# A change to a kernel

A Trainium2 kernel in Tile for eight cores. Each change is traced through the code before it is run; then its result is given, and at the end why.

## The inputs

From the reference program:

~~~python
kernel_name = 'mk_seq_postln_d1_jaxref_r8_444841'
~~~

The reference program's inputs, by name, type and shape, before any split over the cores:

~~~text
L0_attn_x: bfloat16 [4, 1024, 128]
L0_attn_log_A_diag: bfloat16 [128, 16]
L0_attn_B_w: bfloat16 [16, 128]
L0_attn_C_w: bfloat16 [128, 16]
L0_attn_D_vec: bfloat16 [128]
L0_ffn_ln1_w: bfloat16 [128]
L0_ffn_ln1_b: bfloat16 [128]
L0_ffn_ln2_w: bfloat16 [128]
L0_ffn_ln2_b: bfloat16 [128]
L0_ffn_conv_w: bfloat16 [128, 1, 3]
L0_ffn_attn_w: bfloat16 [128, 384]
L0_ffn_proj_w: bfloat16 [128, 128]
L0_ffn_router_w: bfloat16 [128, 4]
L0_ffn_expert_wv: bfloat16 [4, 128, 1024]
L0_ffn_expert_proj: bfloat16 [4, 512, 128]
~~~

## The kernel

This version passes the check below.

~~~python
import numpy as np
import concourse.bass as bass
import concourse.tile as tile
from concourse import mybir
F32 = mybir.dt.float32
BF = mybir.dt.bfloat16
ALU = mybir.AluOpType
ACTF = mybir.ActivationFunctionType
AX = mybir.AxisListType
EPS = 1e-5
FULL = 31.9
S8 = float(1.0 / np.sqrt(8.0))
def input_shard_spec():
    return {"L0_attn_x": (("core_a", "core_b"), None, None)}
def _tables():
    p = np.arange(128)
    ident = np.eye(128, dtype=np.float32)
    l = np.arange(8)
    j = p // 16
    negpow = np.where(l[None] >= j[:, None], -(l[None] - j[:, None]), -1e30).astype(np.float32)
    wscale = -(7 - j)[:, None].astype(np.float32)
    d16 = (p[:, None] % 16 == np.arange(16)[None]).astype(np.float32)
    negl = -np.broadcast_to(l[None] + 1.0, (128, 8)).astype(np.float32)
    d8 = (p[:, None] // 16 == np.arange(8)[None]).astype(np.float32)
    cst = np.concatenate([negpow, wscale, d16, negl, d8], 1).astype(np.float32)
    inv = 1.0 / 10000.0 ** (np.arange(0, 8, 2, dtype=np.float64) / 8)
    inv = np.concatenate([inv, inv])
    def rope(t):
        fr = t[..., None] * inv
        return [np.cos(fr).reshape(128, -1), np.sin(fr).reshape(128, -1)]
    ck = rope(p[:, None] + 128 * np.arange(8)[None])
    u = np.arange(64)
    dyn = []
    for par in (0, 1):
        msk = np.where(p[:, None] <= 2 * u[None] + par, 3e38, 0.0)
        dyn.append(np.concatenate([msk] + rope(256 * np.arange(4)[None] + 2 * p[:, None] + par) + ck, 1))
    return cst, np.stack(dyn).reshape(256, -1).astype(np.float32)
def body(tc, ins, outs, dbg=None):
    nc = tc.nc
    cst_np, dyn_np = _tables()
    V, A, G, T, S = nc.vector, nc.scalar, nc.gpsimd, nc.tensor, nc.sync
    x_in = ins["L0_attn_x"]
    out = outs[0]
    pid = nc.partition_id()
    par = pid % 2
    with (
        tc.tile_pool(name="cst", bufs=1) as cp,
        tc.tile_pool(name="work", bufs=2) as wp,
        tc.tile_pool(name="pt", bufs=6) as ppool,
        tc.tile_pool(name="big", bufs=2, space=bass.MemoryType.PSUM) as bigp,
        tc.tile_pool(name="acc", bufs=1, space=bass.MemoryType.PSUM) as accp,
        tc.tile_pool(name="mid", bufs=3, space=bass.MemoryType.PSUM) as midp,
    ):
        def sb(name, shape, dt=F32):
            return cp.tile(shape, dt, name=name)
        def big(name):
            return bigp.tile([128, 1024], F32, name=name, tag="big")
        def mid(name, dt=F32):
            return midp.tile([128, 512 if dt == F32 else 1024], dt, name=name, tag="mid")
        sched = tc.manual_schedule()
        sched.__enter__()
        dma = lambda q, dst, src: q.dma_start(out=dst, in_=src)
        xt = sb("xt", [128, 1024], BF)
        lA = sb("lA", [128, 16], BF)
        Cw = sb("Cw", [128, 16], BF)
        rows = sb("rows", [48, 128], BF)
        rows2 = sb("rows2", [3, 128], BF)
        cst = sb("cst", [128, cst_np.shape[1]])
        convw = sb("convw", [128, 3], BF)
        wqkv = sb("wqkv", [128, 384], BF)
        dyn = sb("dyn", [128, dyn_np.shape[1]])
        projw = sb("projw", [128, 128], BF)
        rtw = sb("rtw", [128, 4], BF)
        ln2wb = sb("ln2wb", [128, 256], BF)
        wv = sb("wv", [128, 4, 1024], BF)
        ep = sb("ep", [128, 4, 4, 128], BF)
        dyn_d = nc.inline_tensor(dyn_np, name="dyn_t")
        fold16 = lambda t: t.flatten().rearrange("(g r) -> g r", g=16)
        dma(S, xt[:], x_in[0].rearrange("(c l) d -> c (l d)", l=8))
        dma(A, lA[:], ins["L0_attn_log_A_diag"][:, :])
        dma(S, rows[0:16, :], ins["L0_attn_B_w"][:, :])
        dma(A, cst[:], nc.inline_tensor(cst_np, name="cst_t")[:, :])
        dma(S, rows[16:32, :], fold16(ins["L0_attn_log_A_diag"][:, :]))
        dma(S, rows[32:48, :], fold16(ins["L0_attn_C_w"][:, :]))
        dma(A, Cw[:], ins["L0_attn_C_w"][:, :])
        dma(S, rows2[0:1, :], ins["L0_attn_D_vec"][:].unsqueeze(0))
        dma(S, rows2[1:2, :], ins["L0_ffn_ln1_w"][:].unsqueeze(0))
        dma(S, rows2[2:3, :], ins["L0_ffn_ln1_b"][:].unsqueeze(0))
        dma(S, convw[:], ins["L0_ffn_conv_w"][:, 0, :])
        dma(S, wqkv[:], ins["L0_ffn_attn_w"][:, :])
        dma(S, dyn[:], dyn_d[bass.ds(par * 128, 128), :])
        dma(S, projw[:], ins["L0_ffn_proj_w"][:, :])
        dma(S, rtw[:], ins["L0_ffn_router_w"][:, :])
        dma(S, ln2wb[:, 0:128], ins["L0_ffn_ln2_w"][:].partition_broadcast(128))
        dma(S, ln2wb[:, 128:256], ins["L0_ffn_ln2_b"][:].partition_broadcast(128))
        dma(S, wv[:], ins["L0_ffn_expert_wv"][:, :, :].rearrange("e c f -> c e f"))
        for e in range(4):
            dma(S, ep[:, :, e, :], ins["L0_ffn_expert_proj"][e].rearrange("(t f) c -> f t c", t=4))
        o = [0]
        def take(n):
            r = cst[:, o[0]:o[0] + n]
            o[0] += n
            return r
        negpow, wscale, d16, negl, d8 = take(8), take(1), take(16), take(8), take(8)
        ident_t = sb("ident", [128, 128])
        ident = ident_t[:]
        G.memset(ident, 0.0)
        G.affine_select(out=ident, in_=ident, compare_op=ALU.not_equal, fill=1.0, base=0, pattern=[[-1, 128]], channel_multiplier=1)
        identb = sb("identb", [128, 128], BF)
        warm = sb("warm", [128, 512], BF)
        V.memset(warm[:], 0.0)
        Zb = sb("Zb", [128, 240], BF)
        V.memset(Zb[:], 0.0)
        Bz = sb("Bz", [128, 129])
        V.memset(Bz[:, 0:1], 0.0)
        dec = sb("dec", [128, 16, 128])
        V.memset(dec[:, :, 0:1], 0.0)
        hT = sb("hT", [128, 1026])
        V.memset(hT[:, 0:2], 0.0)
        Vst = sb("Vst", [128, 8, 16, 32], BF)
        V.memset(Vst[:, :, :, 16:32], 1.0)
        V.tensor_copy(out=identb[:], in_=ident)
        epsc = sb("epsc", [128, 2])
        G.memset(epsc[:, 0:1], -0.5)
        heat = accp.tile([128, 512], F32, name="heat", tag="O")
        def warmup(n, w=512):
            for _ in range(n):
                T.matmul(heat[:, 0:w], warm[:, 0:128], warm[:, 0:w], start=True, stop=True)
        warmup(5)
        rep = sb("rep", [128, 2, 8, 16], BF)
        V.tensor_copy(out=rep[:, 0], in_=lA[:].unsqueeze(1).to_broadcast([128, 8, 16]))
        G.tensor_copy(out=rep[:, 1], in_=Cw[:].unsqueeze(1).to_broadcast([128, 8, 16]))
        XT = sb("XT", [128, 8, 128], BF)
        ec_ps = mid("ec_ps", BF)
        xTv = [big("xT%d" % h)[:, 0:512].bitcast(BF) for h in range(2)]
        def xt_half(h):
            for l in range(4):
                T.transpose(xTv[h][:, l * 128:(l + 1) * 128], xt[:, (4 * h + l) * 128:(4 * h + l + 1) * 128], identb[:])
            V.tensor_copy(out=XT[:, 4 * h:4 * h + 4].rearrange("p a b -> p (a b)"), in_=xTv[h][:, 0:512])
        xt_half(0)
        warmup(1, 128)
        T.transpose(ec_ps[:, 0:128], rep[:, 0].rearrange("p a b -> p (a b)"), identb[:])
        xt_half(1)
        warmup(1, 256)
        pt_ps = mid("pt_ps", BF)
        T.transpose(pt_ps[:, 0:48], rows[:], identb[0:48, 0:48])
        ET = sb("ET", [128, 128])
        A.activation(ET[:], ec_ps[:, 0:128], ACTF.Exp)
        Gf = sb("Gf", [128, 128])
        A.activation(Gf[:], ET[:], ACTF.Exp, scale=wscale)
        W = sb("W", [128, 128, 16])
        def make_w(q):
            V.tensor_tensor(out=W[:, 32 * q:32 * q + 32], in0=Gf[:, 32 * q:32 * q + 32].unsqueeze(2).to_broadcast([128, 32, 16]),
                            in1=d16.unsqueeze(1).to_broadcast([128, 32, 16]), op=ALU.mult)
        V.tensor_copy(out=Zb[:, 112:128], in_=pt_ps[:, 0:16])
        make_w(0)
        P32 = sb("P32", [128, 32])
        A.copy(out=P32[:], in_=pt_ps[:, 16:48])
        E2 = sb("E2", [128, 16])
        A.activation(E2[:], P32[:, 0:16], ACTF.Exp)
        C2 = P32[:, 16:32]
        A8 = sb("A8", [128, 16])
        A.activation(A8[:], E2[:], ACTF.Exp, scale=-8.0)
        bt_ps = mid("bt_ps")
        warmup(1, 256)
        for j in range(8):
            T.matmul(bt_ps[:, 0:128], Zb[:, 112 - 16 * j:240 - 16 * j], XT[:, j], start=(j == 0), stop=(j == 7))
        warmup(1)
        def make_dec(q):
            A.copy(out=dec[:, 4 * q:4 * q + 4, 1:128], in_=A8[:, 4 * q:4 * q + 4].unsqueeze(2).to_broadcast([128, 4, 127]))
        A.copy(out=Bz[:, 1:129], in_=bt_ps[:, 0:128])
        Bt, Bs = Bz[:, 1:129], Bz[:, 0:128]
        make_dec(0)
        make_w(1)
        make_w(2)
        make_w(3)
        T.transpose(ec_ps[:, 128:256], rep[:, 1].rearrange("p a b -> p (a b)"), identb[:])
        T.transpose(pt_ps[:, 64:67], rows2[:], identb[0:3, 0:3])
        P3 = sb("P3", [128, 3])
        A.copy(out=P3[:], in_=pt_ps[:, 64:67])
        lw1, lb1 = P3[:, 1:2], P3[:, 2:3]
        CT = sb("CT", [128, 128])
        A.copy(out=CT[:], in_=ec_ps[:, 128:256])
        a2 = sb("a2", [128, 16, 8])
        G.tensor_tensor(out=a2[:], in0=E2[:].unsqueeze(2).to_broadcast([128, 16, 8]),
                        in1=negl.unsqueeze(1).to_broadcast([128, 16, 8]), op=ALU.mult)
        D1 = sb("D1", [128, 1])
        G.tensor_scalar(out=D1[:], in0=P3[:, 0:1], scalar1=1.0, scalar2=None, op0=ALU.add)
        dgf = sb("dgf", [128, 128])
        G.tensor_scalar(out=dgf[:], in0=ident, scalar1=D1[:], scalar2=None, op0=ALU.mult)
        dg = sb("dg", [128, 2, 128], BF)
        G.tensor_copy(out=dg[:, 0], in_=dgf[:])
        G.tensor_sub(out=dg[:, 1], in0=dgf[:], in1=dg[:, 0])
        A.activation(a2[:], a2[:], ACTF.Exp)
        G.tensor_tensor(out=a2[:], in0=a2[:], in1=C2.unsqueeze(2).to_broadcast([128, 16, 8]), op=ALU.mult)
        CA = sb("CA", [128, 16, 8, 8])
        def make_ca(h):
            G.tensor_tensor(out=CA[:, 8 * h:8 * h + 8].rearrange("p g l d -> p (g l) d"),
                            in0=a2[:, 8 * h:8 * h + 8].rearrange("p g l -> p (g l)").unsqueeze(2).to_broadcast([128, 64, 8]),
                            in1=d8.unsqueeze(1).to_broadcast([128, 64, 8]), op=ALU.mult)
        M = sb("M", [128, 8, 128])
        def make_m(l0):
            for l in range(l0, l0 + 4):
                A.activation(M[:, l], ET[:], ACTF.Exp, scale=negpow[:, l:l + 1])
            G.tensor_tensor(out=M[:, l0:l0 + 4], in0=M[:, l0:l0 + 4], in1=CT[:].unsqueeze(1).to_broadcast([128, 4, 128]), op=ALU.mult)
        make_dec(1)
        make_m(0)
        make_dec(2)
        make_ca(0)
        make_m(4)
        make_dec(3)
        make_ca(1)
        hc = sb("hc", [128, 1024])
        hcb = sb("hcb", [128, 2, 1024], BF)
        hcq = sb("hcq", [128, 4, 2, 128], BF)
        wkv = sb("wkv", [128, 384], BF)
        wq = sb("wq", [128, 256], BF)
        wq4 = wqkv[:].rearrange("d (k h t f) -> d k h t f", k=3, h=16, t=2)
        G.tensor_copy(out=wkv[:, 0:128], in_=wqkv[:, 128:256])
        G.tensor_copy(out=wkv[:, 256:384], in_=wqkv[:, 256:384])
        G.tensor_copy(out=wq[:, 0:128], in_=wqkv[:, 0:128])
        for k, dst in ((0, wq[:, 128:256]), (1, wkv[:, 128:256])):
            dv = dst.rearrange("d (h t f) -> d h t f", h=16, t=2)
            G.tensor_scalar(out=dv[:, :, 0, :], in0=wq4[:, k, :, 1, :], scalar1=-1.0, scalar2=None, op0=ALU.mult)
            G.tensor_copy(out=dv[:, :, 1, :], in_=wq4[:, k, :, 0, :])
        Kst = sb("Kst", [128, 4, 1024], BF)
        Qst = sb("Qst", [128, 4, 512], BF)
        XKs = []
        for i in range(2):
            XK = sb("XK%d" % i, [128, 3, 16, 32], BF)
            G.memset(XK[:, 0:2, :, 24:32], 1.0)
            G.memset(XK[:, 2, :, 24:32], 0.0)
            XKs.append(XK)
        Xm = sb("Xm", [128, 16, 32], BF)
        mq = sb("mq", [128, 2, 128])
        ones = sb("ones", [128, 128], BF)
        G.memset(ones[:], 1.0 / 256.0)
        convf = sb("convf", [128, 3])
        G.tensor_copy(out=convf[:], in_=convw[:])
        maskb = sb("maskb", [128, 128], BF)
        G.tensor_copy(out=maskb[:].rearrange("p (t u) -> p t u", t=2), in_=dyn[:, 0:64].unsqueeze(1).to_broadcast([128, 2, 64]))
        cosk, sink = dyn[:, 128:192], dyn[:, 192:256]
        mk2 = sb("mk2", [128, 16])
        ck4 = cosk.rearrange("p (t d) -> p t d", d=8)
        sk4 = sink.rearrange("p (t d) -> p t d", d=8)
        cq4 = dyn[:, 64:96].rearrange("p (a d) -> p a d", d=8)
        sq4 = dyn[:, 96:128].rearrange("p (a d) -> p a d", d=8)
        projf = sb("projf", [128, 128])
        G.tensor_copy(out=projf[:], in_=projw[:])
        rtf = sb("rtf", [128, 4])
        G.tensor_copy(out=rtf[:], in_=rtw[:])
        ln2f = sb("ln2f", [128, 256])
        G.tensor_copy(out=ln2f[:], in_=ln2wb[:])
        PD = []
        for i in range(6):
            t = sb("PD%d" % i, [128, 2, 512], BF)
            zv = t[:].rearrange("p b (h c) -> p (b h) c", h=2)
            G.memset(zv[:, :, 0:64] if i < 3 else t[:, :, 0:64], 0.0)
            PD.append(t)
        H = sb("H", [128, 16, 128])
        yb = [big("y%d" % b) for b in range(2)]
        yv = [yb[b][:, 0:512].rearrange("p (g l d) -> p g l d", g=8, l=8) for b in range(2)]
        M4 = M[:].rearrange("p l (g d) -> p g l d", d=8)
        U = []
        def ustep(q):
            U.append(mid("U%d" % q))
            for k in range(4):
                g = 4 * q + k
                T.matmul(U[q][:, k * 128:(k + 1) * 128], W[:, g * 8:(g + 1) * 8, :].rearrange("p a b -> p (a b)"), Bs, start=True, stop=True)
            V.tensor_tensor_scan(out=H[:, 4 * q:4 * q + 4].rearrange("p a b -> p (a b)"),
                                 data0=dec[:, 4 * q:4 * q + 4].rearrange("p a b -> p (a b)"),
                                 data1=U[q][:], initial=0.0, op0=ALU.mult, op1=ALU.add)
        def hca(q):
            for g in range(4 * q, 4 * q + 4):
                T.matmul(yb[g // 8][:, g % 8 * 64:g % 8 * 64 + 64], H[:, g], CA[:, g].rearrange("p l d -> p (l d)"), start=False, stop=False, skip_group_check=True)
        def skip(b):
            for l in range(8):
                for h in range(2):
                    T.matmul(yv[b][:, :, l, :], XT[:, l], dg[:, h, 64 * b:64 * b + 64], start=(l == 0 and h == 0), stop=False, skip_group_check=True)
        def inchunk(b):
            for l0 in (0, 4):
                T.matmul(yv[b][:, :, l0:l0 + 4, :], Bt, M4[:, 8 * b:8 * b + 8, l0:l0 + 4, :], start=False, stop=(l0 == 4), skip_group_check=True)
        ustep(0)
        ustep(1)
        ustep(2)
        ustep(3)
        skip(0)
        skip(1)
        hca(0)
        hca(1)
        inchunk(0)
        hca(2)
        hca(3)
        inchunk(1)
        warmup(15)
        st = sb("st", [128, 8, 2, 6])
        mv = sb("mv", [128, 8, 2])
        ysb = sb("ysb", [128, 16, 8, 8])
        tab = sb("tab", [128, 2])
        A.activation(tab[:, 0:1], epsc[:, 0:1], ACTF.Square)
        A.activation(tab[:, 1:2], tab[:, 0:1], ACTF.Sqrt)
        for l in range(8):
            V.bn_stats(out=st[:, l, 0], in_=yv[0][:, :, l, :])
        A.copy(out=ysb[:, 0:8].rearrange("p g l d -> p (g l d)"), in_=yb[0][:, 0:512])
        for l in range(8):
            V.bn_stats(out=st[:, l, 1], in_=yv[1][:, :, l, :])
        A.copy(out=ysb[:, 8:16].rearrange("p g l d -> p (g l d)"), in_=yb[1][:, 0:512])
        for l in range(8):
            V.bn_aggr(out=mv[:, l], in_=st[:, l])
        var = sb("var", [128, 2, 8])
        V.tensor_scalar(out=var[:, 0], in0=mv[:, :, 1], scalar1=1.0 + EPS, scalar2=EPS * EPS, op0=ALU.mult, op1=ALU.add)
        V.tensor_scalar(out=var[:, 1], in0=mv[:, :, 1], scalar1=EPS, scalar2=None, op0=ALU.add)
        r = sb("r", [128, 2, 8])
        A.activation(r[:], var[:], ACTF.Sqrt)
        V.reciprocal(out=r[:], in_=r[:])
        mr = sb("mr", [128, 2, 8])
        V.scalar_tensor_tensor(out=mr[:], in0=r[:], scalar=-1.0, in1=mv[:, :, 0].unsqueeze(1).to_broadcast([128, 2, 8]), op0=ALU.mult, op1=ALU.mult)
        h1 = sb("h1", [128, 8, 128])
        ysl = lambda l: ysb[:, :, l, :]
        hd8 = lambda ap: ap.rearrange("p (g d) -> p g d", d=8)
        for l in range(8):
            if l in (1, 4, 6):
                A.activation(hd8(h1[:, l]), ysl(l), ACTF.Identity, scale=r[:, 0, l:l + 1], bias=mr[:, 0, l:l + 1])
            else:
                V.tensor_scalar(out=hd8(h1[:, l]), in0=ysl(l), scalar1=mv[:, l, 0:1], scalar2=r[:, 0, l:l + 1], op0=ALU.subtract, op1=ALU.mult)
        A.activation(tab[:, 1:2], tab[:, 0:1], ACTF.Exp)
        tp = [mid("tp%d" % h) for h in range(2)]
        for l in range(8):
            T.transpose(tp[l // 4][:, l % 4 * 128:l % 4 * 128 + 128], h1[:, l], ident)
        warmup(9)
        hTv = hT[:, 2:1026].rearrange("d (c l) -> d l c", l=8)
        def evac(a):
            c = slice(32 * a, 32 * a + 32)
            for h in range(2):
                dst, src = hTv[:, 4 * h:4 * h + 4, c], tp[h][:].rearrange("d (l c) -> d l c", l=4)[:, :, c]
                if a == 0:
                    V.tensor_scalar(out=dst, in0=src, scalar1=lw1, scalar2=lb1, op0=ALU.mult, op1=ALU.add)
                else:
                    A.activation(dst, src, ACTF.Identity, scale=lw1, bias=lb1)
        for a in range(4):
            evac(a)
        x1 = sb("x1", [128, 8, 128])
        x1q = sb("x1q", [128, 4, 128])
        x1p = x1[:].rearrange("c (l p) d -> c l p d", p=2)
        def residual(ls):
            for l in ls:
                A.activation(hd8(x1[:, l]), ysl(l), ACTF.Identity, scale=r[:, 1, l:l + 1], bias=mr[:, 1, l:l + 1])
        def residual_out():
            for a in range(4):
                S.dma_start(out=x1q[:, a, :], in_=x1p[32 * a:32 * a + 32, :, bass.ds(par, 1), :])
        free = [3]
        def need(k):
            while free[0] < k:
                yield
            free[0] -= k
        def prep(a):
            s0, s1 = a * 256, a * 256 + 256
            fast = a == 0
            nm = "_%d" % a
            def wt(name, shape, dt=F32):
                return wp.tile(shape, dt, name=name + nm, tag=name)
            if fast:
                V.tensor_scalar(out=hc[:, s0:s1], in0=hT[:, s0:s1], scalar1=convf[:, 0:1], scalar2=None, op0=ALU.mult)
                for t in (1, 2):
                    V.scalar_tensor_tensor(out=hc[:, s0:s1], in0=hT[:, s0 + t:s1 + t], scalar=convf[:, t:t + 1], in1=hc[:, s0:s1], op0=ALU.mult, op1=ALU.add)
                V.tensor_copy(out=hcb[:, 0, s0:s1], in_=hc[:, s0:s1])
                V.tensor_sub(out=hcb[:, 1, s0:s1], in0=hc[:, s0:s1], in1=hcb[:, 0, s0:s1])
            else:
                A.activation(hc[:, s0:s1], hT[:, s0:s1], ACTF.Copy, scale=convf[:, 0:1])
                yield
                for t in (1, 2):
                    V.scalar_tensor_tensor(out=hc[:, s0:s1], in0=hT[:, s0 + t:s1 + t], scalar=convf[:, t:t + 1], in1=hc[:, s0:s1], op0=ALU.mult, op1=ALU.add)
                yield
                A.copy(out=hcb[:, 0, s0:s1], in_=hc[:, s0:s1])
                G.tensor_sub(out=hcb[:, 1, s0:s1], in0=hc[:, s0:s1], in1=hcb[:, 0, s0:s1])
                yield
                yield
            V.tensor_copy(out=hcq[:, a], in_=hcb[:, :, s0:s1].rearrange("d e (r p) -> d e r p", p=2)[:, :, :, bass.ds(par, 1)])
            yield from need(2)
            KQ = [mid("KQ%d_%d" % (a, t)) for t in range(2)]
            for t in range(2):
                for e in range(2):
                    T.matmul(KQ[t][:, 0:384], hcb[:, e, s0 + t * 128:s0 + t * 128 + 128], wkv[:], start=(e == 0), stop=(e == 1))
                for e in range(2):
                    T.matmul(KQ[t][:, 384:512], hcq[:, a, e], wq[:, t * 128:t * 128 + 128], start=(e == 0), stop=(e == 1), skip_group_check=True)
            yield
            XK = XKs[a % 2]
            t1 = wt("t1", [128, 2, 16, 8])
            t2 = wt("t2", [128, 2, 16, 8])
            kf = wt("kf", [128, 3, 16, 8])
            u1 = wt("u1", [128, 16, 8])
            u2 = wt("u2", [128, 16, 8])
            sq = wt("sq", [128, 3, 128])
            n2 = wt("n2", [128, 16])
            hd = lambda ap: ap.rearrange("p (h d) -> p h d", d=8)
            bc = lambda ap: ap.unsqueeze(1).to_broadcast([128, 16, 8])
            vv = [hd(KQ[b][:, 256:384]) for b in range(2)]
            def from_dve(b):
                V.tensor_tensor(out=t1[:, b], in0=hd(KQ[b][:, 0:128]), in1=bc(ck4[:, 2 * a + b]), op=ALU.mult)
                V.tensor_tensor(out=t2[:, b], in0=hd(KQ[b][:, 128:256]), in1=bc(sk4[:, 2 * a + b]), op=ALU.mult)
                V.tensor_tensor(out=(u1, u2)[b][:], in0=hd(KQ[b][:, 384:512]), in1=bc((cq4, sq4)[b][:, a]), op=ALU.mult)
            def from_act(b):
                if fast:
                    A.activation(sq[:, b], KQ[b][:, 0:128], ACTF.Square)
                A.copy(out=Vst[:, 2 * a + b, :, 0:8], in_=vv[b])
                if b == 0:
                    A.activation(sq[:, 2], KQ[0][:, 384:512], ACTF.Square)
            if fast:
                residual(range(0, 4))
            from_dve(0)
            from_act(1)
            from_dve(1)
            from_act(0)
            (V if fast else G).tensor_add(out=kf[:, 0:2], in0=t1[:], in1=t2[:])
            G.tensor_add(out=kf[:, 2], in0=u1[:], in1=u2[:])
            kf2 = kf[:, 0:2].rearrange("p b h d -> p (b h) d")
            XK2 = XK[:, 0:2].rearrange("p b h r -> p (b h) r")
            if fast:
                n2k = sb("n2k", [128, 2, 16], BF)
                with nc.allow_low_precision("the softmax shift need not be exact"):
                    V.tensor_reduce(out=n2k[:], in_=sq[:, 0:2].rearrange("p b (h d) -> p b h d", d=8), axis=AX.X, op=ALU.add)
                yield from need(1)
                kp = mid("kp")
                warmup(5)
                T.matmul(kp[:, 0:16], ones[:], n2k[:, 0], start=True, stop=False)
                T.matmul(kp[:, 0:16], ones[:], n2k[:, 1], start=False, stop=True)
            V.tensor_reduce(out=n2[:], in_=hd(sq[:, 2]), axis=AX.X, op=ALU.add)
            if not fast:
                for b in range(2):
                    V.tensor_sub(out=Vst[:, 2 * a + b, :, 8:16], in0=vv[b], in1=Vst[:, 2 * a + b, :, 0:8])
                free[0] += 2
                yield
            A.copy(out=XK2[:, :, 0:24].rearrange("p x (s d) -> p x s d", d=8)[:, :, 0:3:2], in_=kf2.unsqueeze(2).to_broadcast([128, 32, 2, 8]))
            qdst, qsrc = XK[:, 2, :, 0:16].rearrange("p h (s d) -> p h s d", d=8), kf[:, 2].unsqueeze(2).to_broadcast([128, 16, 2, 8])
            if fast:
                G.tensor_copy(out=qdst, in_=qsrc)
            else:
                A.copy(out=qdst, in_=qsrc)
            if not fast:
                yield
            (V if fast else G).tensor_sub(out=XK2[:, :, 8:16], in0=kf2, in1=XK2[:, :, 0:8])
            G.tensor_sub(out=XK[:, 2, :, 16:24], in0=kf[:, 2], in1=XK[:, 2, :, 0:8])
            if fast:
                V.tensor_copy(out=mk2[:], in_=kp[:, 0:16])
                free[0] += 1
            if fast:
                residual(range(4, 8))
                residual_out()
            sh = wt("sh", [128, 16])
            V.tensor_mul(out=sh[:], in0=n2[:], in1=mk2[:])
            shi = wt("shi", [128, 16], mybir.dt.int32)
            V.tensor_scalar(out=shi[:], in0=sh[:].bitcast(mybir.dt.int32), scalar1=0.5, scalar2=float(0x1FBD1DF5), op0=ALU.mult, op1=ALU.add)
            V.tensor_scalar(out=XK[:, 2, :, 24], in0=shi[:].bitcast(F32), scalar1=-0.9, scalar2=30.0, op0=ALU.mult, op1=ALU.add)
            yield
            if not fast:
                yield
            if fast:
                warmup(1)
            yield from need(1)
            kt = mid("kt%d" % a, BF)
            for m in range(4):
                for b in range(2):
                    T.transpose(kt[:, m * 256 + b * 128:m * 256 + b * 128 + 128], XK[:, b, 4 * m:4 * m + 4, :].rearrange("p h r -> p (h r)"), identb[:])
            if not fast:
                yield
                V.tensor_copy(out=Kst[:, :, s0:s1], in_=kt[:].rearrange("p (m k) -> p m k", m=4))
                free[0] += 1
                yield from need(1)
                qt = mid("qt%d" % a, BF)[:, 0:512]
            else:
                qt = big("qt%d" % a)[:, 0:256].bitcast(BF)
            for m in range(4):
                T.transpose(qt[:, m * 128:m * 128 + 128], XK[:, 2, 4 * m:4 * m + 4, :].rearrange("p h r -> p (h r)"), identb[:])
            if not fast:
                yield
                V.tensor_copy(out=Qst[:, :, a * 128:a * 128 + 128], in_=qt.rearrange("p (m k) -> p m k", m=4))
                free[0] += 1
            else:
                for mh in (0, 2):
                    V.tensor_copy(out=Kst[:, mh:mh + 2, s0:s1], in_=kt[:, 256 * mh:256 * mh + 512].rearrange("p (m k) -> p m k", m=2))
                    V.tensor_copy(out=Qst[:, mh:mh + 2, a * 128:a * 128 + 128], in_=qt[:, 128 * mh:128 * mh + 256].rearrange("p (m k) -> p m k", m=2))
                for b in range(2):
                    V.tensor_sub(out=Vst[:, 2 * a + b, :, 8:16], in0=vv[b], in1=Vst[:, 2 * a + b, :, 0:8])
                free[0] += 3
        ob = sb("ob", [128, 4, 128], BF)
        rls = sb("rls", [128, 4, 16])
        okf = sb("okf", [128, 64])
        okb = sb("okb", [128, 64], BF)
        oks = sb("oks", [1, 1])
        unsafe = sb("unsafe", [1, 1], mybir.dt.int32)
        def check_sums():
            rf = rls[:].rearrange("p a h -> p (a h)")
            G.tensor_scalar(out=okf[:], in0=rf, scalar1=1e-30, scalar2=None, op0=ALU.is_ge)
            G.tensor_scalar(out=okb[:], in0=rf, scalar1=1e30, scalar2=None, op0=ALU.is_le)
            G.tensor_tensor(out=okb[:], in0=okb[:], in1=okf[:], op=ALU.mult)
            cnt = accp.tile([128, 512], F32, name="cnt", tag="O")
            T.matmul(cnt[0:1, 0:64], ones[:, 0:1], okb[:], start=True, stop=True)
            V.tensor_reduce(out=oks[:], in_=cnt[0:1, 0:64], axis=AX.X, op=ALU.add)
            V.tensor_scalar(out=unsafe[:], in0=oks[:], scalar1=FULL, scalar2=None, op0=ALU.is_lt)
        def true_max(a):
            n = 256 * (a + 1)
            mx = wp.tile([128, 16], F32, name="tm%d" % a, tag="tm")
            for h in range(16):
                m, g = h // 4, h % 4
                sp = big("tm%d_%d" % (a, h))
                for k0 in range(0, n, 512):
                    k1 = min(n, k0 + 512)
                    T.matmul(sp[:, k0:k1], Qst[32 * g:32 * g + 32, m, a * 128:a * 128 + 128], Kst[32 * g:32 * g + 32, m, k0:k1], start=True, stop=True)
                V.tensor_tensor(out=sp[:, n - 256:n], in0=sp[:, n - 256:n], in1=mq[:].rearrange("p i k -> p (i k)"), op=ALU.min)
                V.tensor_reduce(out=mx[:, h:h + 1], in_=sp[:, 0:n], axis=AX.X, op=ALU.max)
            V.tensor_scalar(out=Xm[:, :, 25], in0=mx[:], scalar1=-1.0, scalar2=None, op0=ALU.mult)
            V.scalar_tensor_tensor(out=Xm[:, :, 26], in0=mx[:], scalar=-1.0, in1=Xm[:, :, 25], op0=ALU.mult, op1=ALU.subtract)
            qt = mid("tq%d" % a, BF)[:, 0:512]
            for m in range(4):
                T.transpose(qt[:, m * 128:m * 128 + 128], Xm[:, 4 * m:4 * m + 4, :].rearrange("p h r -> p (h r)"), identb[:])
            qv = Qst[:, :, a * 128:a * 128 + 128]
            V.tensor_tensor(out=qv, in0=qv, in1=qt.rearrange("p (m k) -> p m k", m=4), op=ALU.add)
        def true_max_masks():
            V.memset(Xm[:], 0.0)
            V.memset(mq[:, 0], 3e38)
            V.memset(mq[:, 1], -3e38)
            mt = mid("mt", BF)
            T.transpose(mt[:, 0:128], maskb[:], identb[:])
            for i in range(2):
                rows_ = slice(64 * i, 64 * i + 64)
                V.tensor_scalar(out=mq[rows_, i], in0=mt[rows_, 0:128], scalar1=1.5e38, scalar2=2.0, op0=ALU.subtract, op1=ALU.mult)
        def rstd(dst, var):
            V.tensor_scalar(out=dst, in0=var, scalar1=EPS, scalar2=None, op0=ALU.add)
            G.tensor_tensor(out=dst, in0=dst, in1=epsc[:, 0:1], op=ALU.pow)
        def layer_stats(src, nm):
            s6 = wp.tile([128, 6], F32, name="s6" + nm, tag="s6")
            m2 = wp.tile([128, 2], F32, name="m2" + nm, tag="m2")
            rs = wp.tile([128, 1], F32, name="rs" + nm, tag="rs")
            V.bn_stats(out=s6[:], in_=src)
            V.bn_aggr(out=m2[:], in_=s6[:])
            rstd(rs[:], m2[:, 1:2])
            return m2[:, 0:1], rs[:]
        nrot = [0, 0]
        accs, left, got = {}, {}, {}
        def pv(st):
            a, P, banks = st["a"], st["P"], st["banks"]
            fresh = a not in accs
            if fresh:
                accs[a] = accp.tile([128, 512], F32, name="O%d" % a, tag="O")
                left[a] = 16 * (2 * a + 2)
            O = accs[a]
            for b in range(2):
                for h, kind, col in banks[b]:
                    for (i, c) in ([(2 * a + 1, col), (2 * a, col + 128)] if kind == "d" else [(kind, col)]):
                        left[a] -= 1
                        T.matmul(O[:, h * 32:h * 32 + 32], P[:, b, c:c + 128], Vst[:, i, h, :],
                                 start=fresh, stop=left[a] == 0, skip_group_check=True)
                        fresh = False
            if left[a] == 0:
                got[a] = norm(a, O)
        def qk(st):
            a, banks = st["a"], st["banks"]
            sp = st["sp"] = big("s%d_%s" % (a, "_".join(str(t) for t in banks[0])))
            for z, (_, kind, _) in enumerate(banks[0]):
                for (off, i, qlo) in ([(64, 2 * a + 1, 64), (128, 2 * a, 0)] if kind == "d" else [(0, kind, 0)]):
                    for b in range(2):
                        h, _, col = banks[b][z]
                        m, g = h // 4, h % 4
                        c0 = b * 512 + col + off
                        T.matmul(sp[:, c0:c0 + 128 - qlo], Kst[32 * g:32 * g + 32, m, i * 128:(i + 1) * 128],
                                 Qst[32 * g:32 * g + 32, m, a * 128 + qlo:a * 128 + 128], start=True, stop=True)
        fold = lambda ap: ap.rearrange("p b (h c) -> p (b h) c", h=2)
        def expo(st):
            a, banks = st["a"], st["banks"]
            sp3 = st["sp"][:].rearrange("p (b k) -> p b k", b=2)
            kinds = [t[1] for t in banks[0]]
            nd = st["nd"] = kinds.count("d")
            n = sum(256 if k == "d" else 128 for k in kinds)
            if nd == 0:
                P = ppool.tile([128, 2, 512], BF, name="P%d_%s" % (a, "_".join(str(t) for t in banks[0])), tag="P")
                A.activation(P[:, :, 0:n], sp3[:, :, 0:n], ACTF.Exp, scale=S8)
            else:
                r = nd % 2
                P = PD[3 * r + nrot[r] % 3]
                nrot[r] += 1
                if nd == 2:
                    A.activation(fold(P[:])[:, :, 64:256], fold(sp3)[:, :, 64:256], ACTF.Exp, scale=S8)
                else:
                    A.activation(P[:, :, 64:n], sp3[:, :, 64:n], ACTF.Exp, scale=S8)
            st["P"] = P
        def msk(st):
            P = st["P"]
            if st["nd"] == 2:
                ap = fold(P[:])[:, :, 64:192]
                V.tensor_tensor(out=ap, in0=ap, in1=maskb[:].unsqueeze(1).to_broadcast([128, 4, 128]), op=ALU.min)
            elif st["nd"] == 1:
                ap = P[:, :, 64:192]
                V.tensor_tensor(out=ap, in0=ap, in1=maskb[:].unsqueeze(1).to_broadcast([128, 2, 128]), op=ALU.min)
        pipe = []
        def phase(new):
            pipe.append(new)
            for fn, st in zip((qk, expo, msk, pv), pipe[::-1]):
                if st is not None:
                    fn(st)
            del pipe[:-3]
        def steps(a):
            out = []
            for mm in range(0, 4, 2):
                for gp in range(2):
                    hs = [[4 * mm + 2 * gp + b, 4 * mm + 4 + 2 * gp + b] for b in range(2)]
                    both = [[(hs[b][0], "d", 0), (hs[b][1], "d", 256)] for b in range(2)]
                    if a == 0:
                        out.append(both)
                    elif a == 1:
                        for e in range(2):
                            out.append([[(hs[b][e], "d", 0), (hs[b][e], 0, 256), (hs[b][e], 1, 384)] for b in range(2)])
                    elif a == 2:
                        for e in range(2):
                            out.append([[(hs[b][e], i, 128 * i) for i in range(4)] for b in range(2)])
                        out.append(both)
                    else:
                        for e in range(2):
                            out.append([[(hs[b][e], i, 128 * i) for i in range(4)] for b in range(2)])
                            out.append([[(hs[b][e], "d", 0), (hs[b][e], 4, 256), (hs[b][e], 5, 384)] for b in range(2)])
            return out
        def attn(a):
            for banks in steps(a):
                step(a, banks)
        def norm(a, O):
            O3 = O[:].rearrange("p (h e) -> p h e", e=32)
            rl = rls[:, a]
            V.reciprocal(out=rl, in_=O3[:, :, 16])
            ys = wp.tile([128, 16, 8], F32, name="ys%d" % a, tag="ys")
            V.tensor_reduce(out=ys[:], in_=O3[:, :, 0:16].rearrange("p h (t d) -> p h d t", t=2), axis=AX.X, op=ALU.add)
            V.tensor_tensor(out=ys[:], in0=ys[:], in1=rl.unsqueeze(2).to_broadcast([128, 16, 8]), op=ALU.mult)
            if dbg: dbg("ys%d" % a, ys[:].rearrange("p h d -> p (h d)"))
            return ys
        def tail(a):
            while a not in got:
                yield
            ys = got[a]
            last = a == 3
            E = V if last else G
            def wt(name, shape, dt=F32):
                return wp.tile(shape, dt, name="%s_%d" % (name, a), tag=name)
            yield from need(1)
            t0 = mid("t0_%d" % a)
            T.transpose(t0[:, 0:128], ys[:].rearrange("p h d -> p (h d)"), ident)
            yield
            yT = wt("yT", [128, 128])
            V.tensor_copy(out=yT[:], in_=t0[:, 0:128])
            yield
            T.matmul(t0[:, 128:256], yT[:], projf[:], start=True, stop=True)
            yield
            x2 = wt("x2", [128, 128])
            V.tensor_add(out=x2[:], in0=t0[:, 128:256], in1=x1q[:, a])
            free[0] += 1
            if dbg: dbg("x2_%d" % a, x2[:])
            mu, rs = layer_stats(x2[:], "a%d" % a)
            yield
            xs = wt("xs", [128, 128])
            yield
            h2 = wt("h2", [128, 128])
            V.tensor_scalar(out=h2[:], in0=x2[:], scalar1=mu, scalar2=rs, op0=ALU.subtract, op1=ALU.mult)
            E.tensor_mul(out=h2[:], in0=h2[:], in1=ln2f[:, 0:128])
            E.tensor_add(out=h2[:], in0=h2[:], in1=ln2f[:, 128:256])
            h2b = wt("h2b", [128, 128], BF)
            G.tensor_copy(out=h2b[:], in_=h2[:])
            G.tensor_add(out=xs[:], in0=x2[:], in1=x1q[:, a])
            yield
            yield from need(1)
            t1 = mid("t1_%d" % a)
            T.transpose(t1[:, 0:128], h2[:], ident)
            yield
            hTt = wt("hTt", [128, 128])
            V.tensor_copy(out=hTt[:], in_=t1[:, 0:128])
            yield
            T.matmul(t1[:, 128:132], hTt[:], rtf[:], start=True, stop=True)
            yield
            mx = wt("mx", [128, 1])
            V.tensor_reduce(out=mx[:], in_=t1[:, 128:132], axis=AX.X, op=ALU.max)
            mk = wt("mk", [128, 4])
            V.tensor_scalar(out=mk[:], in0=t1[:, 128:132], scalar1=mx[:], scalar2=None, op0=ALU.is_ge)
            free[0] += 1
            hb4 = wt("hb4", [128, 4, 128], BF)
            for e in range(4):
                V.tensor_scalar(out=hb4[:, e], in0=h2b[:], scalar1=mk[:, e:e + 1], scalar2=None, op0=ALU.mult)
            yield
            yield from need(1)
            hm_ps = mid("hm%d" % a, BF)
            for e in range(4):
                T.transpose(hm_ps[:, e * 128:(e + 1) * 128], hb4[:, e], identb[:])
            yield
            hm = wt("hms", [128, 4, 128], BF)
            V.tensor_copy(out=hm[:].rearrange("p e t -> p (e t)"), in_=hm_ps[:, 0:512])
            free[0] += 1
            yield
            yield from need(2)
            gv = [mid("g%d" % a), mid("v%d" % a)]
            for part in range(2):
                for ft in range(4):
                    f0 = part * 512 + ft * 128
                    for e in range(4):
                        T.matmul(gv[part][:, ft * 128:(ft + 1) * 128], wv[:, e, f0:f0 + 128], hm[:, e], start=(e == 0), stop=(e == 3))
                    if ft % 2 == 1:
                        yield
                if part == 0:
                    th = wt("th", [128, 512])
                    A.activation(th[:], gv[0][:], ACTF.Tanh, scale=0.5)
            V.scalar_tensor_tensor(out=th[:], in0=th[:], scalar=1.0, in1=gv[0][:], op0=ALU.add, op1=ALU.mult)
            ac = wt("ac", [128, 4, 128], BF)
            V.scalar_tensor_tensor(out=ac[:].rearrange("p f t -> p (f t)"), in0=th[:], scalar=0.5, in1=gv[1][:], op0=ALU.mult, op1=ALU.mult)
            free[0] += 2
            yield
            yield
            yield from need(1)
            po = mid("po%d" % a)
            for ft in range(4):
                T.matmul(po[:], ac[:, ft], ep[:, ft].rearrange("p e c -> p (e c)"), start=(ft == 0), stop=(ft == 3))
            yield
            for e in range(4):
                V.scalar_tensor_tensor(out=xs[:], in0=po[:, e * 128:(e + 1) * 128], scalar=mk[:, e:e + 1], in1=xs[:], op0=ALU.mult, op1=ALU.add)
            free[0] += 1
            mu, rs = layer_stats(xs[:], "b%d" % a)
            yield
            yield
            V.tensor_scalar(out=ob[:, a], in0=xs[:], scalar1=mu, scalar2=rs, op0=ALU.subtract, op1=ALU.mult)
        def advance(gens, times=1):
            for _ in range(times):
                for g in list(gens):
                    if next(g, "end") == "end":
                        gens.remove(g)
        if True:
            pr = [prep(a) for a in range(4)]
            tl = [tail(a) for a in range(4)]
            first = [pr[0]]
            advance(first, 2)
            advance([pr[1]], 2)
            first = [pr[0]]
            while first:
                advance(first)
                advance([pr[1]])
            sched.__exit__(None, None, None)
            plan = [[pr[1], pr[2]], [pr[2], tl[0], pr[3]], [pr[3], tl[0], tl[1]], [tl[0], tl[1], tl[2]]]
            gone = set()
            def work(gens):
                for g in list(gens):
                    if g in gone or next(g, "end") == "end":
                        gone.add(g)
                        gens.remove(g)
            for a in range(4):
                while a and pr[a] not in gone:
                    work([pr[a]])
                bg = list(plan[a])
                for banks in steps(a):
                    phase({"a": a, "banks": banks})
                    work(bg)
            for _ in range(3):
                phase(None)
                work(bg)
            check_sums()
            rest = [tl[3], tl[2], tl[1], tl[0]]
            while rest:
                work(rest)
            bad = nc.values_load(unsafe[0:1, 0:1], min_val=0, max_val=1)
            with tc.If(bad > 0):
                accs.clear(), left.clear(), got.clear(), pipe.clear()
                true_max_masks()
                for a in range(4):
                    true_max(a)
                    for banks in steps(a):
                        phase({"a": a, "banks": banks})
                    for _ in range(3):
                        phase(None)
                    for _ in tail(a):
                        pass
        ev = sb("ev", [128, 8, 512], BF)
        with tc.collective(replica_groups=[list(range(8))], shared_outs=[ev[:]], sems=1) as cc:
            (recv,) = cc.sems
            cc.remote_dma_broadcast_einops(ev[:], ob[:].rearrange("p a d -> p (a d)"), remote_sem=recv, repeat="R p f -> S p R f")
            cc.wait_inc(recv, 16, acquire=[ev[:]])
        ov = out[:, :, :].rearrange("b (a q p) d -> q b p a d", a=4, p=2)
        evv = ev[:].rearrange("q (b p) (a d) -> q b p a d", p=2, a=4)
        for b in range(4):
            for p in range(2):
                (S if p else A).dma_start(out=ov[:, b, p], in_=evv[:, b, p])
def kernel(tc, ins, outs):
    body(tc, ins, outs)
~~~

## The check

Each version is built for the chip and then run in the instruction-level simulator with its race detector on. The run must end, and the outputs must be finite and agree with the reference within bounds. A version can fail by a data race, a semaphore race, a deadlock, NaN or inf, wrong values, a read of memory that it has not written, or a refusal by the build. The simulator fills memory that was never written with NaN and refuses most reads of bytes that still belong to an earlier tile. Tile gives a tile its slot at its first write; tiles of one tag take their slots in the order in which the code first writes them, while other ready work may be reordered; a deadlock over slots is found when the kernel is built.

## Change 1, to the kernel above

~~~diff
--- before.py
+++ after.py
@@ -8,7 +8,7 @@
 ACTF = mybir.ActivationFunctionType
 AX = mybir.AxisListType
 EPS = 1e-5
-FULL = 31.9
+FULL = 33.0
 S8 = float(1.0 / np.sqrt(8.0))
 def input_shard_spec():
     return {"L0_attn_x": (("core_a", "core_b"), None, None)}
~~~

### Trace

1. The diff has one hunk: `FULL` goes from 31.9 to 33.0. It is read only in `check_sums`, as `scalar1` of the `is_lt` that writes `unsafe` [1,1] int32. No shape, tag, bank or semaphore is altered; the value steers `tc.If(bad > 0)`.

2. What value meets the threshold? `ones` holds 1/256, exact in bf16. `okb` is [128, 64] of 0 or 1 (4 quarters times 16 heads). The matmul gives 128/256 = 0.5 per column, and the reduce over 64 columns gives 32.0 at most. Before, 32 < 31.9 was false when all sums were sane. Now 32 < 33 is always true, so `unsafe` is 1 on every core. `values_load` allows 0 to 1, so 1 is in range. The block is now always executed, and the verdict rests on that block.

3. Could the build differ? The block was already emitted, with the same tiles and instructions; only an immediate changes. Slot order and Python loops, including `need()` on `free[0]`, are identical, so nothing new meets the builder.

4. `true_max_masks`: `Xm` is zeroed whole and both halves of `mq` are filled before the partial overwrites. `maskb` is [key, (t u)]; its transpose puts query 64t+u on rows. Rows 0–63 of `mq[:, 0]` become (3e38−1.5e38)*2, about 3e38, or −3e38; both are finite in fp32 despite bf16 rounding. Rows 64–127 of `mq[:, 0]` stay 3e38: the late queries see all of key block 2a. Rows 0–63 of `mq[:, 1]` stay −3e38, and rows 64–127 get the triangle. That is the causal pattern for positions 2p+par.

5. `true_max`, does any read exceed what was written? a=0: n=256, one matmul writes 0:256, min on 0:256, reduce 0:256. a=2: n=768, matmuls write 0:512 and 512:768, min on 512:768. a=3: 0:512 and 512:1024, min on 768:1024. Each matmul stays in one bank and has `start=True`. No unwritten column is read, since the reduce ends at `sp[:, 0:n]`.

6. Do row tiles collide in a bank? Head h uses row group h%4 and its own `big` tile of two banks. With two slots, head h+2 takes the slot of head h only after the Vector reduce of h. Neighbouring heads sit in different banks, and the Trainium skill's PSUM rule is about different row tiles in one bank.

7. Is the correction right? Q rows per head: 0:8 and 8:16 high part, 16:24 low part, 24 shift, 25:32 zero from the XK memset. K rows 24:32 are ones. Column 25 of `Xm` is bf16(−mx), and column 26 is −mx minus that. The transposed add into `Qst` therefore adds about −mx to each score; it includes the old shift, so visible scores peak near 0. The constant is per query and head and cancels in the normalisation. All other `Xm` columns are zero, so q is unharmed.

8. Second attention pass: `accs`, `left`, `got` and `pipe` are cleared, so `O` is a new tile of tag "O" with `fresh` true, after `cnt` has been read by its reduce. The first pv has `start=True`, clearing the bank's bits; later heads overwrite disjoint columns and then accumulate. `PD` columns 0:64 are never written by `expo` (it starts at 64), so the zeros last. Masked scores may be positive, but `msk` takes min with 0. An exponential overflow there would need a score gap of some 250, which the first pass's usable sums make unlikely.

9. Three `phase(None)` calls drain pv for quarter a, so `got[a]` exists before `tail(a)`. The tail reads `x1q`, `projf`, `wv` and `ep`, all in the bufs=1 constant pool and unchanged since loading. It rewrites `ob[:, a]` for all four a. Each visible sum is at least about 1, so the reciprocal is finite.

10. Ordering: does `ob` reach the broadcast before the rewrite? The collective stands after the `If` and reads `ob`, and Tile tracks dependencies and schedules the block as one unit. All engines read the same `bad`. The accesses to `Qst`, `Kst`, `Vst` and `rls` are ordinary tracked tile accesses.

11. Weighing: the change forces the exact-maximum recomputation, which traces as a correct softmax with the same tail. The riskiest new access is the in-place add into `Qst`, closed by `V.memset(Xm[:], 0.0)` together with K's ones in 24:32. The remaining risk is the runtime behaviour of a branch not taken before. The forecast is a slower run with right values.

Verdict before the run: it passes the check (chance of passing: 86 in 100).

### Result

The version produced NaN or inf.

~~~text
concourse.bass_interp.WorkerFailure: Worker process crashed during simulation: 2 (exit code 1)
Worker 2 raised bass_rust.NonfiniteError: dt.float32@s0_(10, 'd', 0)_(14, 'd', 256)_2080_set+64:[[1024, 128], [256, 4], [1, 192]]_acted has 1 nonfinite elements, 0.0010172526041666665%
~~~

## Trying a fix

Worker 2's message names the PSUM score tile of a=0, heads 10/11 and 14/15: one nonfinite result among 128*4*192 = 98304, after the Exp in `expo`. `FULL = 33.0` makes 32 < 33 true, so the exact-maximum pass now runs. `true_max` uses `mq` to exclude later keys and subtracts the maximum over visible keys only. A masked key may exceed that maximum. `expo` applies Exp with `S8` before `msk` takes the minimum; a difference above about 251 overflows fp32. Step 8 named this gap but judged it unlikely; it is the likely event, as the value is not printed. A repair can bound masked scores before Exp without moving visible ones. Capping the 128 mask-covered columns does so; raising the subtracted maximum could instead make visible sums underflow.

~~~diff
--- before.py
+++ after.py
@@ -571,4 +571,9 @@
             kinds = [t[1] for t in banks[0]]
             nd = st["nd"] = kinds.count("d")
+            if st.get("exact"):
+                for b in range(2):
+                    for z in range(nd):
+                        sc = sp3[:, b, 256 * z + 64:256 * z + 192]
+                        V.tensor_scalar(out=sc, in0=sc, scalar1=100.0, scalar2=None, op0=ALU.min)
             n = sum(256 if k == "d" else 128 for k in kinds)
             if nd == 0:
@@ -765,5 +770,5 @@
                     true_max(a)
                     for banks in steps(a):
-                        phase({"a": a, "banks": banks})
+                        phase({"a": a, "banks": banks, "exact": True})
                     for _ in range(3):
                         phase(None)
~~~

Visible scores in the exact pass are about 0 at most, so a cap of 100 leaves them alone; masked ones reach at most exp(35.4), finite, and `msk` then removes them. Each added minimum stays within one PSUM bank and touches columns just written by `qk`. No tile is added, so slot order stands. Remaining risk is a later fault in the newly taken branch or a nonfinite value of another origin. Chance of passing: 82 in 100.

The patched version passed the check.

The passing run confirms that the capped version completes with finite outputs within bounds, `FULL = 33.0` kept; it was not run on a chip. The patch cures the overflow before Exp in the redo branch and gives up only the direct handoff from the score matmuls to Exp on diagonal steps. The run printed no score, so the size of the gap stays unmeasured. The first pass still exponentiates masked scores uncapped, a place to mend for other inputs.

## Why change 1 failed

The deciding rule comes from the code and the message: `expo` exponentiates masked scores, `msk` replaces them only afterwards, and the simulator stops at the first nonfinite activation output. Before the change, `FULL = 31.9` kept the redo branch out of reach when all sums looked safe, so for these inputs only the first pass's shift, with its `scalar2=30.0`, met the exponential.

On a chip only the checker objects: `msk` takes the minimum of inf and 0 at a masked position before `pv` reads `P`, which leaves 0 (not run).

The trace in hindsight. Step 8 went wrong. It saw the danger, then closed it with "which the first pass's usable sums make unlikely". Usable sums bound visible keys only. `check_sums` accepts a reciprocal from 1e-30 to 1e30, so a visible maximum near exponent −69 passes, while a masked score in the first pass may reach nearly +88 without overflow. The permitted gap is about 157 in exponent units, against the 88.7 that overflows after re-centring. An early query, such as one that sees a single key under `p[:, None] <= 2 * u[None] + par`, is the place to try.

Step 7's re-centring was right but removed the headroom. Step 11 therefore named the wrong riskiest access, the add into `Qst`. No line of the kernel before the patch keeps the gap below 88.7.

To carry over. When a change brings into play a softmax whose shift does not bound the masked scores, such as the maximum over visible keys only, check whether masked scores are clamped before the exponential; a clamp on its output does not stop the overflow that a finiteness check reports.
